# A change to a kernel

A Trainium2 kernel in Tile for eight cores. Each change is traced through the code before it is run; then its result is given, and at the end why.

## The inputs

From the reference program:

~~~python
kernel_name = 'mk_xattn_ffn_d1_seqx_r4_2b3bef'
~~~

The reference program's inputs, by name, type and shape, before any split over the cores:

~~~text
x: bfloat16 [8, 512, 512]
ctx_2048: bfloat16 [8, 1601, 512]
L0_xattn_wq: bfloat16 [512, 512]
L0_xattn_bq: bfloat16 [512]
L0_xattn_wkv: bfloat16 [1024, 512]
L0_xattn_bkv: bfloat16 [1024]
L0_xattn_wp: bfloat16 [512, 512]
L0_xattn_bp: bfloat16 [512]
L0_ffn_w_gate: bfloat16 [512, 8]
L0_ffn_wi_0: bfloat16 [8, 512, 256]
L0_ffn_wi_1: bfloat16 [8, 512, 256]
L0_ffn_wo: bfloat16 [8, 256, 512]
~~~

## The kernel

This version passes the check below.

~~~python
import contextlib
from collections import deque
import ml_dtypes
import numpy as np
from concourse import bass, mybir
from concourse.kernels.custom_comms.mesh import tile_mesh_allgather_device
F32 = mybir.dt.float32
BF16 = mybir.dt.bfloat16
I32 = mybir.dt.int32
U32 = mybir.dt.uint32
ACT = mybir.ActivationFunctionType
ALU = mybir.AluOpType
AX = mybir.AxisListType
ENG = mybir.EngineType
CORES = ("core_a", "core_b", "hbm")
P = 128
T = 512
D = 512
KD = D // P
M = 1601
NK = 13
MP = NK * P
H = 16
DH = 32
E = 8
FM = 256
EPS = 1e-5
MAGIC = 12582912.0
SCALE = 1.0 / float(np.sqrt(DH))
CHUNKS = ((0, 2), (2, 1), (3, 1))
DEN_LO, DEN_HI = 1e-30, 1e30
def input_shard_spec():
    return {"x": (CORES, None, None), "ctx_2048": (CORES, None, None)}
def kernel(tc, ins, outs):
    body(tc, ins, outs)
def body(tc, ins, outs):
    nc = tc.nc
    x, ctx, out = ins["x"], ins["ctx_2048"], outs[0]
    ident_dram = nc.inline_tensor(np.eye(P).astype(ml_dtypes.bfloat16))
    iota_dram = nc.inline_tensor(np.tile(np.arange(E, dtype=np.float32), (P, 1)))
    with contextlib.ExitStack() as st:
        cst = st.enter_context(tc.sbuf_pool(name="cst", bufs=1))
        wrk = st.enter_context(tc.sbuf_pool(name="wrk", bufs=2))
        pp = st.enter_context(tc.sbuf_pool(name="pp", bufs=6))
        ps = st.enter_context(tc.psum_pool(name="ps", bufs=1))
        pairs = [ps.tile([P, 2, 512], F32, name=f"pair{i}") for i in range(2)]
        singles = [ps.tile([P, 512], F32, name=f"single{i}") for i in range(4)]
        early_cm = tc.sbuf_pool(name="early", bufs=1)
        early = early_cm.__enter__()
        xs = cst.tile([P, 4, D], BF16, name="xs")
        wq = early.tile([P, 4, D], BF16, name="wq")
        wkv = ins["L0_xattn_wkv"]
        wkT = [early.tile([P, KD, P], BF16, name="wkT0"), early.tile([P, KD, 3 * P], BF16, name="wkTr")]
        wvT = early.tile([P, KD, D], BF16, name="wvT")
        cx = [early.tile([P, KD, 512], BF16, name="cxa"), early.tile([P, KD, 512], BF16, name="cxb"),
              early.tile([P, KD, 640], BF16, name="cxc")]
        ident = cst.tile([P, P], BF16, name="ident")
        iota8 = cst.tile([P, E], F32, name="iota8")
        bqt = cst.tile([P, 4], BF16, name="bqt")
        bkt = cst.tile([P, 4], BF16, name="bkt")
        bv = cst.tile([P, D], BF16, name="bv")
        bp = cst.tile([P, D], BF16, name="bp")
        wp = early.tile([P, 4, D], BF16, name="wp")
        wg = cst.tile([P, KD, E], BF16, name="wg")
        wi0 = cst.tile([P, E, KD, FM], BF16, name="wi0")
        wi1 = cst.tile([P, E, KD, FM], BF16, name="wi1")
        wo = cst.tile([P, E, 2, D], BF16, name="wo")
        xr = x[0].rearrange("(t p) d -> p t d", p=P)
        wqr = ins["L0_xattn_wq"].rearrange("(t p) d -> p t d", p=P)
        ld = nc.sync.dma_start
        ldT = nc.sync.dma_start_transpose
        ld(xs[:, 0:2, :], xr[:, 0:2, :])
        ldT(wkT[0][:], wkv[0:P, :])
        ld(wq[:, 0, :], wqr[:, 0, :])
        ldT(cx[0][:], ctx[0, 0:512, :])
        ld(bkt[:], ins["L0_xattn_bkv"][0:D].rearrange("(t p) -> p t", p=P))
        ld(ident[:], ident_dram[:])
        ldT(wvT[:], wkv[D:2 * D, :])
        ld(bqt[:], ins["L0_xattn_bq"].rearrange("(t p) -> p t", p=P))
        ld(bv[:], ins["L0_xattn_bkv"][D:2 * D].unsqueeze(0).broadcast_to([P, D]))
        ldT(cx[1][:], ctx[0, 512:1024, :])
        ld(cx[2][:, :, 576:577], ctx[0, 1600:1601, :].rearrange("o (k p) -> p k o", p=P))
        ldT(cx[2][:, :, 0:576], ctx[0, 1024:1600, :])
        ldT(wkT[1][:], wkv[P:D, :])
        ld(xs[:, 2:4, :], xr[:, 2:4, :])
        ld(wq[:, 1:4, :], wqr[:, 1:4, :])
        ld(wp[:], ins["L0_xattn_wp"].rearrange("(t p) d -> p t d", p=P))
        ld(iota8[:], iota_dram[:])
        ld(bp[:], ins["L0_xattn_bp"][:].unsqueeze(0).broadcast_to([P, D]))
        ld(wg[:], ins["L0_ffn_w_gate"].rearrange("(t p) e -> p t e", p=P))
        for e0 in (0, 4):
            ld(wi0[:, e0:e0 + 4], ins["L0_ffn_wi_0"][e0:e0 + 4].rearrange("e (k p) m -> p e k m", p=P))
            ld(wi1[:, e0:e0 + 4], ins["L0_ffn_wi_1"][e0:e0 + 4].rearrange("e (k p) m -> p e k m", p=P))
        for e0 in (0, 4):
            ld(wo[:, e0:e0 + 4], ins["L0_ffn_wo"][e0:e0 + 4].rearrange("e (k p) d -> p e k d", p=P))
        KT = [cst.tile([P, MP], BF16, name=f"KT{g}") for g in range(4)]
        QT = [cst.tile([P, T], BF16, name=f"QT{g}") for g in range(4)]
        V = [cst.tile([P, H, 34], BF16, name=f"V{j}") for j in range(NK)]
        ones = cst.tile([P, P], BF16, name="ones")
        recs = cst.tile([P, 4, H], F32, name="recs")
        oam = cst.tile([P, 4, 4], F32, name="oam")
        for g in range(4):
            nc.gpsimd.memset(KT[g][:, M:MP], 0.0)
        nc.gpsimd.memset(V[12][:], 0.0)
        for j in range(NK):
            nc.gpsimd.memset(V[j][:(P if j < 12 else 65), :, 32:33], 1.0)
        nc.gpsimd.memset(ones[:], 1.0)
        def scales(am, n=1):
            s = wrk.tile([P, n], F32, name=f"qs{n}")
            nc.vector.tensor_scalar(s[:], am, 1.0 / 127.0, 1e-8, op0=ALU.mult, op1=ALU.max)
            r = wrk.tile([P, n], F32, name=f"qr{n}")
            nc.vector.reciprocal(r[:], s[:])
            return s, r
        def absmax(dst, src):
            nc.vector.tensor_reduce(dst, src, axis=AX.X, op=ALU.max, apply_absolute_value=True)
        def quant(src, dst, s, r, eng=None):
            eng = eng or nc.vector
            rq = wrk.tile([P, D], F32, name="rq")
            eng.tensor_scalar(rq[:], src, r, MAGIC, op0=ALU.mult, op1=ALU.add)
            eng.tensor_scalar(dst, rq[:], MAGIC, s, op0=ALU.subtract, op1=ALU.mult)
        def qdq(src, dst):
            am = wrk.tile([P, 1], F32, name="am")
            absmax(am[:], src)
            s, r = scales(am[:])
            quant(src, dst, s[:], r[:])
        def rstd_of(dst, var, n=1):
            v = wrk.tile([P, 2, n], F32, name=f"nv{n}")
            nc.vector.tensor_scalar(v[:, 0, :], var, EPS, None, op0=ALU.add)
            nc.vector.tensor_scalar(v[:, 1, :], var, EPS, 0.25, op0=ALU.add, op1=ALU.mult)
            yi = wrk.tile([P, 2, n], I32, name=f"nyi{n}")
            nc.vector.tensor_scalar(yi[:, 1, :], v[:, 0, :].bitcast(I32), -0.5, float(0x5F3759DF), op0=ALU.mult, op1=ALU.add)
            y = yi[:, 1, :].bitcast(F32)
            a = wrk.tile([P, 6, n], F32, name=f"na{n}")
            nc.vector.tensor_tensor(a[:, 4, :], y, y, op=ALU.mult)
            nc.vector.tensor_tensor(a[:, 0, :], a[:, 4, :], v[:, 0, :], op=ALU.mult)
            nc.vector.scalar_tensor_tensor(a[:, 1, :], a[:, 0, :], -3.0, y, op0=ALU.add, op1=ALU.mult)
            nc.vector.tensor_tensor(a[:, 5, :], a[:, 1, :], a[:, 1, :], op=ALU.mult)
            nc.vector.tensor_tensor(a[:, 2, :], a[:, 5, :], v[:, 1, :], op=ALU.mult)
            nc.vector.scalar_tensor_tensor(a[:, 3, :], a[:, 2, :], -3.0, a[:, 1, :], op0=ALU.add, op1=ALU.mult)
            nc.vector.tensor_scalar(dst, a[:, 3, :], 0.25, None, op0=ALU.mult)
        pst = {"av": 0, "held": None, "clock": 0}
        used = {}
        def take(n):
            pst["clock"] += 1
            used[n] = pst["clock"]
            return n
        def lru():
            cand = [n for n in range(4) if n != pst["av"] and n != pst["held"]]
            return min(cand, key=lambda n: used.get(n, 0))
        def bank(kind="any", hold=False):
            n = take(lru())
            if hold:
                pst["held"] = n
            return singles[n][:]
        def next_av():
            n = lru()
            take(pst["av"])
            pst["av"] = n
            return singles[n][:, 0:264].rearrange("p (q h c) -> p q h c", q=2, h=4)
        def transpose4(src, b):
            v = b[:, 0:256].bitcast(BF16).rearrange("p (k c) -> p k c", k=4)
            for k in range(4):
                nc.tensor.transpose(v[:, k, :], src[:, k * P:(k + 1) * P], ident[:])
            return v
        def put_T(src, dst, kind, act=False):
            v = transpose4(src, bank(kind))
            if act:
                nc.scalar.copy(dst, v)
            else:
                nc.any.tensor_copy(dst, v)
        xT = early.tile([P, KD, T], BF16, name="xT")
        wqT = early.tile([P, KD, D], BF16, name="wqT")
        wpT = cst.tile([P, KD, D], BF16, name="wpT")
        xq = early.tile([P, 4, D], BF16, name="xq")
        wqq = early.tile([P, 4, D], BF16, name="wqq")
        wpq = early.tile([P, 4, D], BF16, name="wpq")
        def qproj(g, q0, q1, kind):
            pq = bank(kind)
            for k in range(KD):
                nc.tensor.matmul(pq[:, 0:q1 - q0], wqT[:, k, g * P:(g + 1) * P], xT[:, k, q0:q1], start=(k == 0), stop=(k == KD - 1))
            nc.vector.tensor_scalar(QT[g][:, q0:q1], pq[:, 0:q1 - q0], bqt[:, g:g + 1], None, op0=ALU.add)
        def kproj(g, b, kind, act=False):
            n = 512 if b < 3 else 65
            src = cx[b][:, :, 0:512] if b < 3 else cx[2][:, :, 512:577]
            w = wkT[0] if g == 0 else wkT[1][:, :, (g - 1) * P:g * P]
            pk = bank(kind)
            for k in range(KD):
                nc.tensor.matmul(pk[:, 0:n], w[:, k, :], src[:, k, :], start=(k == 0), stop=(k == KD - 1))
            dst = KT[g][:, b * 512:b * 512 + n]
            if act:
                nc.scalar.activation(dst, pk[:, 0:n], ACT.Identity, bias=bktf[:, g:g + 1])
            else:
                nc.vector.tensor_scalar(dst, pk[:, 0:n], bktf[:, g:g + 1], None, op0=ALU.add)
        def vproj(j, kind, evac=True):
            n = P if j < 12 else 65
            pc = min(j // 4, 2)
            c0 = (j - 4 * pc) * P
            pv = bank(kind)
            for k in range(KD):
                nc.tensor.matmul(pv[:n, :], cx[pc][:, k, c0:c0 + n], wvT[:, k, :], start=(k == 0), stop=(k == KD - 1))
            def finish():
                if evac:
                    nc.any.tensor_copy(V[j][:n, :, 0:32], pv[:n, :].rearrange("p (h d) -> p h d", h=H))
                else:
                    nc.scalar.copy(V[j][:n, :, 0:32], pv[:n, :].rearrange("p (h d) -> p h d", h=H))
            if not evac:
                return finish
            finish()
        fill_q = deque()
        def add(cost, fn, deadline=None, notbefore=-1):
            fill_q.append((cost, fn, deadline, notbefore))
        def fill(i, budget, spent, kind):
            while fill_q:
                cost, fn, dl, nb = fill_q[0]
                must = any(d is not None and d <= i for _, _, d, _ in fill_q)
                if not must and (spent >= budget or nb > i):
                    break
                fill_q.popleft()
                fn(kind)
                spent += cost
            return spent
        def drain():
            while fill_q:
                fill_q.popleft()[1]("any")
        def qk(b, hps):
            c, steps = b
            t0, QTL = CHUNKS[c]
            CQ, q0 = QTL * P, t0 * P
            for s, (g, j) in enumerate(steps):
                for hp in hps:
                    for h in range(2):
                        r = (hp * 2 + h) * 32
                        nc.tensor.matmul(pairs[hp][:, h, s * CQ:(s + 1) * CQ],
                                         KT[g][r:r + 32, j * P:(j + 1) * P], QT[g][r:r + 32, q0:q0 + CQ],
                                         start=True, stop=True)
            pts = []
            for hp in hps:
                pt = pp.tile([P, 2, 512], BF16, name="pt")
                nc.scalar.activation(pt[:], pairs[hp][:], ACT.Exp, scale=SCALE)
                pts.append(pt)
            return pts
        av = {}
        def avs(b, pts):
            c, steps = b
            t0, QTL = CHUNKS[c]
            CQ = QTL * P
            o = os_[c]
            for s, (g, j) in enumerate(steps):
                if j == 0:
                    av["t"] = next_av()
                a = av["t"]
                for hh in range(4):
                    for qt in range(QTL):
                        nc.tensor.matmul(a[:, qt, hh, :], pts[hh // 2][:, hh % 2, s * CQ + qt * P:s * CQ + (qt + 1) * P],
                                         V[j][:, g * 4 + hh, 0:33], start=(j == 0 and hh == 0 and qt == 0), stop=(j == NK - 1), skip_group_check=True)
                if j == NK - 1:
                    rec = recs[:, t0:t0 + QTL, g * 4:(g + 1) * 4]
                    nc.vector.reciprocal(rec, a[:, 0:QTL, :, 32])
                    nc.vector.tensor_tensor(o[:, :, g * P:(g + 1) * P].rearrange("p q (h d) -> p q h d", h=4),
                                            a[:, 0:QTL, :, 0:32], rec.unsqueeze(3).broadcast_to([P, QTL, 4, DH]), op=ALU.mult)
                    og = o[:, :, g * P:(g + 1) * P]
                    nc.gpsimd.tensor_tensor(og, og, bv[:, g * P:(g + 1) * P].unsqueeze(1).broadcast_to([P, QTL, P]), op=ALU.add)
                    nc.vector.tensor_reduce(oam[:, t0:t0 + QTL, g], o[:, :, g * P:(g + 1) * P], axis=AX.X, op=ALU.max, apply_absolute_value=True)
        def make_post(t0, QTL, o, y, base):
            CQ = QTL * P
            EP = 1 if QTL == 2 else 2
            sfx = "a" if t0 != 2 else "b"
            x2 = chp.tile([P, QTL, D], F32, name=f"x2_{sfx}")
            xnT = chp.tile([P, KD, CQ], BF16, name=f"xnT_{sfx}")
            Wb = chp.tile([P, E, CQ], BF16, name=f"Wb_{sfx}")
            it = chp.tile([P, E, 2, CQ], BF16, name=f"it_{sfx}")
            oq, oTs, xhs, xls, dgs = {}, {}, {}, {}, {}
            def a0(qt):
                oq[qt] = wrk.tile([P, D], BF16, name="oq")
                am = wrk.tile([P, 1], F32, name="am")
                nc.vector.tensor_reduce(am[:], oam[:, t0 + qt, :], axis=AX.X, op=ALU.max)
                s, r = scales(am[:])
                quant(o[:, qt, :], oq[qt][:], s[:], r[:])
            def a1(qt, kind):
                oTs[qt] = wrk.tile([P, KD, P], BF16, name="oT")
                put_T(oq[qt], oTs[qt][:], kind)
            def b1(qt, kind):
                t = t0 + qt
                xb = wrk.tile([P, D], F32, name="xb")
                nc.gpsimd.tensor_tensor(xb[:], xs[:, t, :], bp[:], op=ALU.add)
                py = bank(kind)
                for k in range(KD):
                    nc.tensor.matmul(py, oTs[qt][:, k, :], wpT[:, k, :], start=(k == 0), stop=(k == KD - 1))
                nc.vector.tensor_tensor(x2[:, qt, :], py, xb[:], op=ALU.add)
                s6 = wrk.tile([P, 6], F32, name="s6")
                mv = wrk.tile([P, 2], F32, name="mv2")
                nc.vector.bn_stats(s6[:], x2[:, qt, :])
                nc.vector.bn_aggr(mv[:], s6[:])
                rstd = wrk.tile([P, 1], F32, name="rstd2")
                rstd_of(rstd[:], mv[:, 1:2])
                xf = wrk.tile([P, D], F32, name="xf")
                nc.vector.tensor_scalar(xf[:], x2[:, qt, :], mv[:, 0:1], rstd[:], op0=ALU.subtract, op1=ALU.mult)
                xh = wrk.tile([P, D], BF16, name="xh")
                nc.vector.tensor_copy(xh[:], xf[:])
                xl = wrk.tile([P, D], BF16, name="xl")
                nc.gpsimd.tensor_tensor(xl[:], xf[:], xh[:], op=ALU.subtract)
                xhs[qt], xls[qt] = xh, xl
            def c1(qt, kind):
                put_T(xhs[qt], xnT[:, :, qt * P:(qt + 1) * P], kind)
            def c2(qt, kind):
                xlT = wrk.tile([P, KD, P], BF16, name="xlT")
                put_T(xls[qt], xlT[:], kind)
                xls[qt] = xlT
            def e1(qt, kind):
                pl = bank(kind)
                for i in range(2 * KD):
                    lhs = xnT[:, i % KD, qt * P:(qt + 1) * P] if i < KD else xls[qt][:, i % KD, :]
                    nc.tensor.matmul(pl[:, 0:E], lhs, wg[:, i % KD, :], start=(i == 0), stop=(i == 2 * KD - 1))
                lg = wrk.tile([P, E], F32, name="lg")
                nc.vector.tensor_copy(lg[:], pl[:, 0:E])
                m8 = wrk.tile([P, 8], F32, name="m8")
                i8 = wrk.tile([P, 8], U32, name="i8")
                nc.vector.max_with_indices(m8[:], i8[:], lg[:])
                i8f = wrk.tile([P, 2], F32, name="i8f")
                nc.vector.tensor_copy(i8f[:], i8[:, 0:2])
                df = wrk.tile([P, 1], F32, name="df")
                nc.vector.tensor_tensor(df[:], m8[:, 0:1], m8[:, 1:2], op=ALU.subtract)
                th = wrk.tile([P, 1], F32, name="tw")
                nc.scalar.activation(th[:], df[:], ACT.Tanh, scale=0.5)
                w12 = wrk.tile([P, 2], F32, name="w12")
                nc.vector.tensor_scalar(w12[:, 0:1], th[:], 0.25, 0.25, op0=ALU.mult, op1=ALU.add)
                nc.vector.tensor_scalar(w12[:, 1:2], th[:], -0.25, 0.25, op0=ALU.mult, op1=ALU.add)
                wa = wrk.tile([P, E], F32, name="wa")
                nc.vector.tensor_scalar(wa[:], iota8[:], i8f[:, 0:1], w12[:, 0:1], op0=ALU.is_equal, op1=ALU.mult)
                wb = wrk.tile([P, E], F32, name="wb")
                nc.vector.tensor_scalar(wb[:], iota8[:], i8f[:, 1:2], w12[:, 1:2], op0=ALU.is_equal, op1=ALU.mult)
                w = wrk.tile([P, E], F32, name="w")
                nc.vector.tensor_tensor(w[:], wa[:], wb[:], op=ALU.add)
                dg = wrk.tile([P, E, P], BF16, name="dg")
                nc.vector.tensor_tensor(dg[:], w[:].unsqueeze(2).broadcast_to([P, E, P]), ident[:].unsqueeze(1).broadcast_to([P, E, P]), op=ALU.mult)
                dgs[qt] = dg
            pend = []
            done = {"g": 0}
            def g1(qt, hf, kind):
                pw = bank(kind)
                nc.tensor.matmul(pw, ones[:], dgs[qt][:, hf * 4:(hf + 1) * 4, :].rearrange("p e c -> p (e c)"), start=True, stop=True)
                nc.vector.tensor_copy(Wb[:, hf * 4:(hf + 1) * 4, qt * P:(qt + 1) * P], pw.rearrange("p (e c) -> p e c", e=4))
                done["g"] += 1
                if done["g"] == 2 * QTL:
                    for f in pend:
                        f()
            def up(e, ms, kind):
                n = len(ms) * CQ
                ph = bank(kind)
                for which, wi in ((0, wi0), (1, wi1)):
                    for mi, m in enumerate(ms):
                        for k in range(KD):
                            nc.tensor.matmul(ph[:, which * n + mi * CQ:which * n + (mi + 1) * CQ], wi[:, e, k, m * P:(m + 1) * P], xnT[:, k, :],
                                             start=(k == 0), stop=(k == KD - 1))
                th = wrk.tile([P, 256], F32, name="th", bufs=3)
                nc.scalar.activation(th[:], ph[:, 0:n], ACT.Tanh, scale=0.5)
                sl = wrk.tile([P, 256], F32, name="sl", bufs=3)
                nc.vector.scalar_tensor_tensor(sl[:], th[:], 1.0, ph[:, 0:n], op0=ALU.add, op1=ALU.mult)
                hh = wrk.tile([P, 256], BF16, name="hh", bufs=6)
                nc.vector.tensor_tensor(hh[:], sl[:], ph[:, n:2 * n], op=ALU.mult)
                def weigh(eng=nc.gpsimd):
                    eng.tensor_tensor(it[:, e, ms[0]:ms[0] + len(ms), :], hh[:].rearrange("p (m c) -> p m c", c=CQ),
                                      Wb[:, e, :].unsqueeze(1).broadcast_to([P, len(ms), CQ]), op=ALU.mult)
                if done["g"] == 2 * QTL:
                    weigh(nc.vector if e == E - 1 else nc.gpsimd)
                else:
                    pend.append(weigh)
            po = {}
            def down(qt, piece):
                if piece == 0:
                    po[qt] = bank(hold=True)
                for e in range(piece * 2, piece * 2 + 2):
                    for m in range(2):
                        nc.tensor.matmul(po[qt], it[:, e, m, qt * P:(qt + 1) * P], wo[:, e, m, :], start=(e == 0 and m == 0), stop=(e == E - 1 and m == 1))
                if piece == 3:
                    pst["held"] = None
                    nc.vector.tensor_tensor(y[:, qt * D:(qt + 1) * D], po[qt], x2[:, qt, :], op=ALU.add)
            R = range(QTL)
            ups = [(e, ms) for e in range(E) for ms in (((0,), (1,)) if QTL == 2 else ((0, 1),))]
            for qt in R:
                a0(qt)
            for qt in R:
                add(0.27, lambda k, qt=qt: a1(qt, k), None, base + 2 + qt)
            for qt in R:
                add(1.05, lambda k, qt=qt: b1(qt, k), None, base + 3 + qt)
            for qt in R:
                add(0.27, lambda k, qt=qt: c1(qt, k), None, base + 6 + qt)
            for e, ms in ups[:1]:
                add(1.05, lambda k, e=e, ms=ms: up(e, ms, k), None, base + 6 + QTL)
            for qt in R:
                add(0.27, lambda k, qt=qt: c2(qt, k))
            for e, ms in ups[1:2]:
                add(1.05, lambda k, e=e, ms=ms: up(e, ms, k))
            for qt in R:
                add(0.3, lambda k, qt=qt: e1(qt, k))
            for e, ms in ups[2:5]:
                add(1.05, lambda k, e=e, ms=ms: up(e, ms, k))
            for qt in R:
                for hf in range(2):
                    add(0.3, lambda k, qt=qt, hf=hf: g1(qt, hf, k))
            for e, ms in ups[5:]:
                add(1.05, lambda k, e=e, ms=ms: up(e, ms, k))
            for qt in R:
                for pc in range(4):
                    add(1.05, lambda k, qt=qt, pc=pc: down(qt, pc))
        bktf = cst.tile([P, 4], F32, name="bktf")
        mv1 = cst.tile([P, 4, 2], F32, name="mv1")
        rstd1 = cst.tile([P, 4], F32, name="rstd1")
        nmr1 = cst.tile([P, 4], F32, name="nmr1")
        am1 = cst.tile([P, 12], F32, name="am1")
        def ln_stats(ts):
            a, b = ts[0], ts[-1] + 1
            for t in ts:
                s6 = wrk.tile([P, 6], F32, name="s6")
                nc.vector.bn_stats(s6[:], xs[:, t, :])
                nc.vector.bn_aggr(mv1[:, t, :], s6[:])
            rstd_of(rstd1[:, a:b], mv1[:, a:b, 1], b - a)
            nc.vector.scalar_tensor_tensor(nmr1[:, a:b], mv1[:, a:b, 0], -1.0, rstd1[:, a:b], op0=ALU.mult, op1=ALU.mult)
        def ln_apply(t, act):
            xn = wrk.tile([P, D], F32, name="xf")
            if act:
                nc.scalar.activation(xn[:], xs[:, t, :], ACT.Identity, bias=nmr1[:, t:t + 1], scale=rstd1[:, t:t + 1])
            else:
                nc.vector.tensor_scalar(xn[:], xs[:, t, :], mv1[:, t, 0:1], rstd1[:, t:t + 1], op0=ALU.subtract, op1=ALU.mult)
            return xn
        with tc.manual_schedule(engines={ENG.PE, ENG.DVE, ENG.Activation}):
            warm = cst.tile([P, 2], F32, name="warm")
            epst = cst.tile([P, 1], F32, name="epst")
            nc.vector.memset(warm[:], 0.0)
            nc.vector.memset(epst[:], EPS)
            nc.scalar.activation(warm[:, 0:1], warm[:, 1:2], ACT.Sqrt, bias=epst[:])
            for t in range(2):
                s6 = wrk.tile([P, 6], F32, name="s6")
                nc.vector.bn_stats(s6[:], xs[:, t, :])
                nc.vector.bn_aggr(mv1[:, t, :], s6[:])
            sd = cst.tile([P, 2], F32, name="sd1")
            nc.scalar.activation(sd[:], mv1[:, 0:2, 1], ACT.Sqrt, bias=epst[:])
            nc.scalar.activation(warm[:, 0:1], warm[:, 1:2], ACT.Exp)
            absmax(am1[:, 4:5], wq[:, 0, :])
            nc.vector.reciprocal(rstd1[:, 0:2], sd[:])
            xn0 = ln_apply(0, False)
            absmax(am1[:, 0:1], xn0[:])
            xn1 = ln_apply(1, False)
            s, r = scales(am1[:, 0:1])
            absmax(am1[:, 1:2], xn1[:])
            quant(xn0[:], xq[:, 0, :], s[:], r[:])
            s, r = scales(am1[:, 1:2])
            sw, rw = scales(am1[:, 4:5])
            nc.vector.tensor_copy(bktf[:], bkt[:])
            kproj(0, 0, "any", act=True)
            put_T(xq[:, 0, :], xT[:, :, 0:P], "any", act=True)
            vproj_mm0 = vproj(0, "any", evac=False)
            quant(xn1[:], xq[:, 1, :], s[:], r[:])
            quant(wq[:, 0, :], wqq[:, 0, :], sw[:], rw[:])
            vproj_mm0()
            put_T(xq[:, 1, :], xT[:, :, P:2 * P], "any", act=True)
            put_T(wqq[:, 0, :], wqT[:, :, 0:P], "any", act=True)
            qproj(0, 0, 256, "any")
        def qw(t, src, dst):
            qdq(src[:, t, :], dst[:, t, :])
        def need_k(g, b):
            return max((13 * g + 4 * b) // 2 - 1, 0)
        def qx(t):
            xn = ln_apply(t, False)
            qdq(xn[:], xq[:, t, :])
        add(1.05, lambda k: kproj(0, 1, k), need_k(0, 1))
        for j in range(1, NK):
            add(1.05, lambda k, j=j: vproj(j, k), j // 2 + 1)
            if j == 2:
                add(0.0, lambda k: qw(1, wq, wqq))
            if j == 5:
                add(1.05, lambda k: kproj(0, 2, k), need_k(0, 2))
            if j == 8:
                add(0.3, lambda k: put_T(wqq[:, 1, :], wqT[:, :, P:2 * P], k))
            if j == 9:
                add(0.2, lambda k: kproj(0, 3, k), need_k(0, 3))
                add(0.55, lambda k: qproj(1, 0, 256, k), need_k(1, 0))
                add(1.05, lambda k: kproj(1, 0, k), need_k(1, 0))
        add(0.0, lambda k: qw(2, wq, wqq))
        for b in range(1, 4):
            add(1.05 if b < 3 else 0.2, lambda k, b=b: kproj(1, b, k), need_k(1, b))
        add(0.0, lambda k: qw(3, wq, wqq))
        for g in (2, 3):
            add(0.3, lambda k, g=g: put_T(wqq[:, g, :], wqT[:, :, g * P:(g + 1) * P], k))
            add(1.05, lambda k, g=g: kproj(g, 0, k), need_k(g, 0))
            add(0.55, lambda k, g=g: qproj(g, 0, 256, k), need_k(g, 0))
            for b in range(1, 4):
                add(1.05 if b < 3 else 0.2, lambda k, g=g, b=b: kproj(g, b, k), need_k(g, b))
            if g == 2:
                add(0.0, lambda k: (ln_stats((2, 3)), qx(2), qx(3)))
        add(0.3, lambda k: put_T(xq[:, 2, :], xT[:, :, 2 * P:3 * P], k))
        add(0.3, lambda k: put_T(xq[:, 3, :], xT[:, :, 3 * P:4 * P], k))
        for t in range(4):
            add(0.0, lambda k, t=t: qw(t, wp, wpq))
        for g in range(4):
            add(0.55, lambda k, g=g: qproj(g, 256, T, k))
        for t in range(4):
            add(0.3, lambda k, t=t: put_T(wpq[:, t, :], wpT[:, :, t * P:(t + 1) * P], k))
        y0 = cst.tile([P, 2 * D], BF16, name="y0")
        y1 = cst.tile([P, D], BF16, name="y1")
        y2 = cst.tile([P, D + 2], BF16, name="y2")
        os_ = [cst.tile([P, q, D], F32, name=f"o{t}") for t, q in CHUNKS]
        def gather(c, y, w):
            t0, QTL = CHUNKS[c]
            every_t = evp.tile([P, 8, 2 * D], BF16, name="every")
            every = every_t[:].rearrange("p r w -> p (r w)")[:, 0:8 * w].rearrange("p (r w) -> p r w", w=w)
            tile_mesh_allgather_device(tc, every, y[:, 0:w], "R p f -> S p R f", replica_groups=[list(range(8))])
            for r in range(8):
                nc.sync.dma_start(out[r, t0 * P:(t0 + QTL) * P].rearrange("(t p) d -> p t d", p=P), every[:, r, 0:QTL * D].rearrange("p (t d) -> p t d", d=D))
            return every
        bursts, first = [], {}
        for c, (t0, QTL) in enumerate(CHUNKS):
            ns = 512 // (QTL * P)
            steps = [(g, j) for g in range(4) for j in range(NK)]
            first[len(bursts)] = c
            bursts += [(c, steps[i:i + ns]) for i in range(0, len(steps), ns)]
        ys = (y0, y1, y2)
        BUDGET = (1.15, 1.7, 1.7)
        with tc.manual_schedule(engines={ENG.PE}):
            prev, early_pts, credit = None, [], 0.0
            for i, b in enumerate(bursts):
                pts = early_pts + qk(b, (1,) if early_pts else (0, 1))
                early_pts = []
                credit += BUDGET[b[0]]
                ready = sum(f[0] for f in fill_q if f[3] <= i)
                must = any(f[2] is not None and f[2] <= i for f in fill_q)
                dense = must or (credit >= 2.0 and ready >= 1.0)
                sp = 0.0
                if dense:
                    sp = fill(i, 1.0, 0.0, "any")
                if prev is not None:
                    avs(*prev)
                if i in first and i > 0:
                    c = first[i] - 1
                    if c == 0:
                        drain()
                        early_cm.__exit__(None, None, None)
                        evp = st.enter_context(tc.sbuf_pool(name="evp", bufs=1))
                        chp = evp
                    else:
                        add(0.0, lambda k, c=c: gather(c - 1, ys[c - 1], CHUNKS[c - 1][1] * D))
                    make_post(CHUNKS[c][0], CHUNKS[c][1], os_[c], ys[c], i)
                if dense:
                    sp = fill(i, 2.0, sp, "any")
                    credit = min(credit - sp, 2.0)
                elif i + 1 < len(bursts):
                    early_pts = qk(bursts[i + 1], (0,))
                prev = (b, pts)
            avs(*prev)
            add(0.0, lambda k: gather(1, y1, D))
            make_post(CHUNKS[2][0], CHUNKS[2][1], os_[2], y2, 0)
            drain()
            gather(2, y2, D)
~~~

## The check

Each version is built for the chip and then run in the instruction-level simulator with its race detector on. The run must end, and the outputs must be finite and agree with the reference within bounds. A version can fail by a data race, a semaphore race, a deadlock, NaN or inf, wrong values, a read of memory that it has not written, or a refusal by the build. The simulator fills memory that was never written with NaN and refuses most reads of bytes that still belong to an earlier tile. Tile gives a tile its slot at its first write; tiles of one tag take their slots in the order in which the code first writes them, while other ready work may be reordered; a deadlock over slots is found when the kernel is built. The race detector takes semaphore waits and drains, with what follows from them, as order. Queue order serves between TensorE's matmuls and transposes, except in the row-tile case below; on another engine it does not order a compute instruction's write after an earlier compute instruction's read, whatever the distance. It also counts as data races, when nothing orders them, two engines on one PSUM bank and 32-partition quadrant, reads included; two matmuls from different row tiles of one tiling mode into one bank and quadrant; and two Pool instructions in which different Q7 cores both read or both write the same 16 partitions, the cores being counted from each operand's start partition. A wait on an engine's compute instruction covers its earlier compute instructions. Most reads of SBUF or PSUM bytes last written under another tensor's name are refused, padding included.

## Change 1, to the kernel above

~~~diff
--- before.py
+++ after.py
@@ -206,22 +206,41 @@
             if not evac:
                 return finish
             finish()
-        fill_q = deque()
-        def add(cost, fn, deadline=None, notbefore=-1):
-            fill_q.append((cost, fn, deadline, notbefore))
-        def fill(i, budget, spent, kind):
-            while fill_q:
-                cost, fn, dl, nb = fill_q[0]
-                must = any(d is not None and d <= i for _, _, d, _ in fill_q)
-                if not must and (spent >= budget or nb > i):
+        bulk, chain = deque(), []
+        clk = {"now": 0.0}
+        def add(cost, fn, deadline=None, ready=None):
+            bulk.append((cost, fn, deadline, ready))
+        def next_item(i, force=False):
+            if any(x[2] is not None and x[2] <= i for x in bulk):
+                return bulk.popleft()
+            for n, st_ in enumerate(chain):
+                if st_["at"]() <= clk["now"]:
+                    chain.pop(n)
+                    return (st_["cost"], st_["fn"], None, None)
+            if bulk and (bulk[0][3] is None or bulk[0][3]()):
+                return bulk.popleft()
+            if force and chain:
+                st_ = chain.pop(0)
+                return (st_["cost"], st_["fn"], None, None)
+            return None
+        def fill(i, budget):
+            spent = 0.0
+            while True:
+                must = any(x[2] is not None and x[2] <= i for x in bulk)
+                if not must and spent >= budget:
                     break
-                fill_q.popleft()
-                fn(kind)
-                spent += cost
+                it_ = next_item(i)
+                if it_ is None:
+                    break
+                it_[1]("any")
+                spent += it_[0]
+                clk["now"] += it_[0]
             return spent
         def drain():
-            while fill_q:
-                fill_q.popleft()[1]("any")
+            while bulk or chain:
+                it_ = next_item(10 ** 6, True)
+                it_[1]("any")
+                clk["now"] += it_[0]
         def qk(b, hps):
             c, steps = b
             t0, QTL = CHUNKS[c]
@@ -261,7 +280,7 @@
                     og = o[:, :, g * P:(g + 1) * P]
                     nc.gpsimd.tensor_tensor(og, og, bv[:, g * P:(g + 1) * P].unsqueeze(1).broadcast_to([P, QTL, P]), op=ALU.add)
                     nc.vector.tensor_reduce(oam[:, t0:t0 + QTL, g], o[:, :, g * P:(g + 1) * P], axis=AX.X, op=ALU.max, apply_absolute_value=True)
-        def make_post(t0, QTL, o, y, base):
+        def make_post(t0, QTL, o, y, then=None):
             CQ = QTL * P
             EP = 1 if QTL == 2 else 2
             sfx = "a" if t0 != 2 else "b"
@@ -298,7 +317,7 @@
                 xh = wrk.tile([P, D], BF16, name="xh")
                 nc.vector.tensor_copy(xh[:], xf[:])
                 xl = wrk.tile([P, D], BF16, name="xl")
-                nc.gpsimd.tensor_tensor(xl[:], xf[:], xh[:], op=ALU.subtract)
+                nc.vector.tensor_tensor(xl[:], xf[:], xh[:], op=ALU.subtract)
                 xhs[qt], xls[qt] = xh, xl
             def c1(qt, kind):
                 put_T(xhs[qt], xnT[:, :, qt * P:(qt + 1) * P], kind)
@@ -377,32 +396,41 @@
                     nc.vector.tensor_tensor(y[:, qt * D:(qt + 1) * D], po[qt], x2[:, qt, :], op=ALU.add)
             R = range(QTL)
             ups = [(e, ms) for e in range(E) for ms in (((0,), (1,)) if QTL == 2 else ((0, 1),))]
+            t_ = {}
+            start = clk["now"]
+            def step(name, qt, cost, fn, at):
+                def run(k):
+                    fn(k)
+                    t_[name, qt] = clk["now"] + cost
+                chain.append(dict(cost=cost, fn=run, at=at))
+            def after(name, qt, lat):
+                return lambda: t_[name, qt] + lat if (name, qt) in t_ else 1e9
+            def open_bulk():
+                for e, ms in ups:
+                    add(1.05, lambda k, e=e, ms=ms: up(e, ms, k), None, lambda: done["g"] == 2 * QTL or len(pend) < 5)
+                for qt in R:
+                    for pc in range(4):
+                        add(1.05, lambda k, qt=qt, pc=pc: down(qt, pc), None, lambda: done["g"] == 2 * QTL)
+                if then is not None:
+                    add(0.0, then)
+            def c1_(qt, k):
+                c1(qt, k)
+                if qt == QTL - 1:
+                    open_bulk()
             for qt in R:
                 a0(qt)
             for qt in R:
-                add(0.27, lambda k, qt=qt: a1(qt, k), None, base + 2 + qt)
+                step("a", qt, 0.27, lambda k, qt=qt: a1(qt, k), lambda qt=qt: start + 1.8 + qt)
             for qt in R:
-                add(1.05, lambda k, qt=qt: b1(qt, k), None, base + 3 + qt)
+                step("b", qt, 1.05, lambda k, qt=qt: b1(qt, k), after("a", qt, 1.0))
             for qt in R:
-                add(0.27, lambda k, qt=qt: c1(qt, k), None, base + 6 + qt)
-            for e, ms in ups[:1]:
-                add(1.05, lambda k, e=e, ms=ms: up(e, ms, k), None, base + 6 + QTL)
+                step("c", qt, 0.27, lambda k, qt=qt: c1_(qt, k), after("b", qt, 4.4))
             for qt in R:
-                add(0.27, lambda k, qt=qt: c2(qt, k))
-            for e, ms in ups[1:2]:
-                add(1.05, lambda k, e=e, ms=ms: up(e, ms, k))
-            for qt in R:
-                add(0.3, lambda k, qt=qt: e1(qt, k))
-            for e, ms in ups[2:5]:
-                add(1.05, lambda k, e=e, ms=ms: up(e, ms, k))
+                step("d", qt, 0.27, lambda k, qt=qt: c2(qt, k), after("b", qt, 5.0))
+                step("e", qt, 0.3, lambda k, qt=qt: e1(qt, k), after("d", qt, 1.0))
             for qt in R:
                 for hf in range(2):
-                    add(0.3, lambda k, qt=qt, hf=hf: g1(qt, hf, k))
-            for e, ms in ups[5:]:
-                add(1.05, lambda k, e=e, ms=ms: up(e, ms, k))
-            for qt in R:
-                for pc in range(4):
-                    add(1.05, lambda k, qt=qt, pc=pc: down(qt, pc))
+                    step("g", qt, 0.3, lambda k, qt=qt, hf=hf: g1(qt, hf, k), after("e", qt, 4.5))
         bktf = cst.tile([P, 4], F32, name="bktf")
         mv1 = cst.tile([P, 4, 2], F32, name="mv1")
         rstd1 = cst.tile([P, 4], F32, name="rstd1")
@@ -465,7 +493,7 @@
             qdq(xn[:], xq[:, t, :])
         add(1.05, lambda k: kproj(0, 1, k), need_k(0, 1))
         for j in range(1, NK):
-            add(1.05, lambda k, j=j: vproj(j, k), j // 2 + 1)
+            add(1.05, lambda k, j=j: vproj(j, k), j // 2)
             if j == 2:
                 add(0.0, lambda k: qw(1, wq, wqq))
             if j == 5:
@@ -515,19 +543,16 @@
             first[len(bursts)] = c
             bursts += [(c, steps[i:i + ns]) for i in range(0, len(steps), ns)]
         ys = (y0, y1, y2)
-        BUDGET = (1.15, 1.7, 1.7)
+        BUDGET = (1.12, 1.6, 1.6)
+        def post(c):
+            make_post(CHUNKS[c][0], CHUNKS[c][1], os_[c], ys[c], lambda k, c=c: gather(c, ys[c], CHUNKS[c][1] * D))
         with tc.manual_schedule(engines={ENG.PE}):
-            prev, early_pts, credit = None, [], 0.0
+            prev, credit = None, 0.0
+            pts = qk(bursts[0], (0,))
             for i, b in enumerate(bursts):
-                pts = early_pts + qk(b, (1,) if early_pts else (0, 1))
-                early_pts = []
+                began = clk["now"]
                 credit += BUDGET[b[0]]
-                ready = sum(f[0] for f in fill_q if f[3] <= i)
-                must = any(f[2] is not None and f[2] <= i for f in fill_q)
-                dense = must or (credit >= 2.0 and ready >= 1.0)
-                sp = 0.0
-                if dense:
-                    sp = fill(i, 1.0, 0.0, "any")
+                pts = pts + qk(b, (1,))
                 if prev is not None:
                     avs(*prev)
                 if i in first and i > 0:
@@ -537,17 +562,14 @@
                         early_cm.__exit__(None, None, None)
                         evp = st.enter_context(tc.sbuf_pool(name="evp", bufs=1))
                         chp = evp
-                    else:
-                        add(0.0, lambda k, c=c: gather(c - 1, ys[c - 1], CHUNKS[c - 1][1] * D))
-                    make_post(CHUNKS[c][0], CHUNKS[c][1], os_[c], ys[c], i)
-                if dense:
-                    sp = fill(i, 2.0, sp, "any")
-                    credit = min(credit - sp, 2.0)
-                elif i + 1 < len(bursts):
-                    early_pts = qk(bursts[i + 1], (0,))
+                    post(c)
+                credit -= fill(i, 1.0 if credit >= 0.5 else 0.0)
                 prev = (b, pts)
+                if i + 1 < len(bursts):
+                    pts = qk(bursts[i + 1], (0,))
+                    credit -= fill(i, credit if credit >= 0.5 else 0.0)
+                credit = min(credit, 2.0)
+                clk["now"] = max(clk["now"] + 1.15, began + 1.85)
             avs(*prev)
-            add(0.0, lambda k: gather(1, y1, D))
-            make_post(CHUNKS[2][0], CHUNKS[2][1], os_[2], y2, 0)
+            post(2)
             drain()
-            gather(2, y2, D)
~~~

### Trace

1. Hunks in order.
 - `fill_q` becomes FIFO `bulk` plus list `chain` with modelled clock `clk["now"]`; `fill` and `drain` are rewritten.
 - `make_post` loses `base` and gains `then`.
 - `xl` moves from GpSimd to VectorE (tag `xl`, 2 slots).
 - The post steps go into `chain`; ups, downs and the gather go into `bulk` through `open_bulk`.
 - The vproj deadline goes from `j // 2 + 1` to `j // 2`.
 - `BUDGET` drops to 1.12/1.6/1.6. In the main loop the pair-0 qk always runs one burst ahead, and both fills come after `avs(prev)`.
 - `post(c)` carries its own gather; the end is `post(2)`, `drain()`.

2. V before use. Chunk 0 has two steps per burst, so burst b reads V[2b] and V[2b+1]. `avs` of burst b runs in trip b+1, before that trip's fills. Trip 0: `vproj(1)` has deadline 0, so `must` pops `kproj(0,1)` and then `vproj(1)`; V[0] was written before the loop. Trip 1 runs avs of burst 0 (V0, V1), then forces V2 and V3 (deadline 1). V12 has deadline 6 and is read in trip 7. The shortened deadline is exactly what the later fill needs.

3. K before the early qk. `qk(bursts[i + 1], (0,))` follows trip i's first fill, so a block used in burst B needs deadline B-1. `need_k` gives that. (0,1): first step 4, burst 2, deadline 1. (0,3): step 12, burst 6, deadline 5. (1,0) and `qproj(1,0,256)`: step 13, burst 6, deadline 5. (3,3): step 51, burst 25, deadline 24. With a budget of 0.0, `must` still pops FIFO until no deadline is due. Burst 0's qk before the loop reads KT[0] columns 0:256 and QT[0][:,0:256], both produced in the prologue.

4. Does the early qk of burst 26, issued in trip 25, read QT[0][:,256:384] before `qproj(0,256,T)`? That qproj has no deadline and `drain()` comes only in trip 26, so the credits must be run.
 - Cumulative costs: kproj(0,1) and twelve vproj 13.65; through the whole `for j` loop 16.8; through kproj(1,3) 19.1; g=2 ends at 23.3. Then put_T 23.6, k(3,0) 24.65, qproj(3) 25.2, k(3,1) 26.25, k(3,2) 27.3, k(3,3) 27.5, two put_T of xq 28.1, qproj(0,256) 28.65.
 - Trip 22 forces k(3,2): spent 27.3 against 23 × 1.12 = 25.76, credit -1.54. Trip 23: -0.42, nothing.
 - Trip 24: 0.70, so the budget is 1.0. Pops: k(3,3) 0.2, put_T 0.5, put_T 0.8, four free qw, then qproj(0,256), reaching 1.35. Stop.
 - So QT[0][:,256:512] is written in trip 24. Trip 25 has credit 0.47 and fills nothing, but its qk needs only g=0, since burst 26 is g=0, j=0..3. Trip 26's pair-1 qk also reads QT[0]. The other three qproj run in trip 26's drain, before the g=1 bursts. The margin is one trip, and it holds.

5. First drain and the early pool. At trip 26 `chain` is empty and every bulk entry has `ready` None, so `next_item(10 ** 6, True)` pops each entry. All early readers are issued before `early_cm.__exit__`. `evp` and `chp` are bound before `post(0)`, and `avs` of burst 25 has just finished `os_[0]` and `oam`.

6. Can chain steps run out of dependency order? b waits for `t_["a",qt] + 1.0`, c for b + 4.4, d for b + 5.0, e for d + 1.0, g for e + 4.5; a missing key gives 1e9. The scan is in list order, and for two tiles qt 0's times precede qt 1's, so c(1), which opens the ups, follows c(0). Thus xnT is whole before any `up`. e reads xnT and the replaced `xls[qt]`, both earlier. A forced `chain.pop(0)` takes the oldest step, whose predecessors are gone.

7. Slots of `hh` (6). An up is popped only while `len(pend) < 5` or the weights exist, so at most five unweighted hh are live when g completes. A sixth would not be issued, and `drain` then forces chain steps. An empty chain means all g are done, so `next_item` cannot return None there.

8. Tag `_a` in evp is shared by chunks 0 and 2 with one slot. Could chunk 2's b1 write `x2_a` ahead of chunk 0's last `down` in the issue order, leaving a slot cycle? The clock after trip 26, relative to start: a0 and a1 in trip 28, b0 and b1 in trip 29 (t_b 5.9 and 6.95), nothing in 30 and 31, and c0, c1, d0, d1 in trip 32, which opens the ups.
 - After those, credit is about 2.5; trips 33 to 51 add 19 × 1.6 = 30.4, about 32.9.
 - Work left: e and g 1.8, ups 16.8, downs 8.4, chunk 1's chain 2.76, about 29.8.
 - g0 becomes due near 18.5, about trip 34, while five ups absorb 5.25, so blocking is short. Chunk 0 ends around trip 50, before `post(2)`. Any small remainder still goes out first, because in the final drain chunk 2's a needs 1.8 and b another 1.0 of clock, about three bulk pops.

9. Other rotating tags. oq, oT, xh, xl, xlT and dg have two slots. Chunk 0 uses two of each and reads them by about trip 36; chunk 1 starts at trip 39. Chunk 1's chain is short and done before trip 52. `pt` has six slots; at most five are live (prev 2, current 2, next 1).

10. PSUM. `lru` excludes the av and held banks. Downs stay FIFO in `bulk`, so only one tile holds a bank, and piece 3 clears it; chain steps between pieces use the remaining two. Each bank's evacuation is issued in the same call as its matmuls. In qk each (hp,h) bank still receives one row tile.

11. The moved subtraction: `xf` and `xh` are SBUF tiles starting at partition 0. The Trainium skill asks that two SBUF inputs of one VectorE instruction start in the same quadrant, and they do.

12. Gathers run in order 0, 1, 2, each behind its downs in FIFO. `every` has one slot, whose reuse waits for the earlier output DMAs. The helper's cross-core handshake is not printed.

13. Weighing: no fault was found. The riskiest new access is the unconditional early qk of burst 26 on QT[0][:,256:384], closed by trip 24's `fill(i, 1.0 if credit >= 0.5 else 0.0)`, which reaches qproj(0,256). Next is the reuse of `x2_a`, closed by the credit sum. The forecast is a pass.

Verdict before the run: it passes the check (chance of passing: 82 in 100).

### Result

The version passed the check.

## Why change 1 passed

A near version read memory that it had not written, or went out of bounds:

~~~text
concourse.bass_interp.WorkerFailure: Worker process crashed during simulation: 1 (exit code 1), 2 (exit code 1), 3 (exit code 1), 4 (exit code 1), 5 (exit code 1), 6 (exit code 1), 7 (exit code 1), 8 (exit code 1)
Worker 1 raised RuntimeError: Attempt to read data for sbuf tensor V1_170 (id: 34) accessed memory that's partially uninitialized
(The other workers' errors are in this exception's `raised`, and on stderr.)
~~~

From that version to this one:

~~~diff
--- before.py
+++ after.py
@@ -494,5 +494,5 @@
         add(1.05, lambda k: kproj(0, 1, k), need_k(0, 1))
         for j in range(1, NK):
-            add(1.05, lambda k, j=j: vproj(j, k), j // 2 + 1)
+            add(1.05, lambda k, j=j: vproj(j, k), j // 2)
             if j == 2:
                 add(0.0, lambda k: qw(1, wq, wqq))
~~~

The easiest place to break was V in the first trips. `avs` of burst b reads V[2b] and V[2b+1] in trip b+1, and this change removes the fill that stood before `avs(*prev)`; both fills now come after it. Each vproj must therefore be issued by trip j // 2, and `add(1.05, lambda k, j=j: vproj(j, k), j // 2)` does that.

In trip 0 vproj(1) has deadline 0. The `must` test in `fill` keeps popping past the budget: kproj(0,1), then vproj(1). Trip 1 then finds V0 and V1 written.

The near version kept `j // 2 + 1`. In its trip 0 credit is 1.12 and the budget 1.0, so kproj(0,1) at 1.05 ends the first fill. The remaining 0.07 gives the second fill a budget of 0.0. Trip 1 runs `avs` before any fill, and V1 holds only the memset of `32:33`. The message says exactly that: V1 "partially uninitialized".

The kernel before the change was safe with `j // 2 + 1` because `must` made trip 1 dense and `sp = fill(i, 1.0, 0.0, "any")` ran before `avs`. The deciding rule comes from the code's issue order and the check's refusal of unwritten bytes.

On a chip. No chip run of this version is shown, and a pass in the simulator leaves that open.

The trace in hindsight. Step 2 decided it: the shorter deadline is what the later fill needs, as the near run confirms. Step 13 ranked burst 26's QT read as riskiest instead; step 4's sums recount correctly (credit 0.70, then qproj(0,256) in trip 24).

Step 9, "at most five are live (prev 2, current 2, next 1)": `avs(*prev)` is issued before the next burst's early qk, so the count in issue order is four.

Step 10, "Each bank's evacuation is issued in the same call as its matmuls": `vproj(0, "any", evac=False)`, `down` and the `avs` accumulators span calls; `held` and `av` cover the last two.

Step 12 left the gather helper's handshake unseen; the pass settles it for the simulator only.

To carry over. When a scheduling change moves deadline-driven producer work from before a consumer to after it in a loop trip, recompute each deadline against the trip that reads, starting with the first two trips.
